# Chunk 1's token projection split into four steps and moved earlier in the slot schedule, with its squares kept in other buffers and the work around the chunk seam reordered

A Trainium2 kernel in raw Bass, reviewed for correctness before it was run.

## The reference

~~~python
import numpy as np
import jax
import jax.numpy as jnp
def _softmax(x, axis=-1):
    return jax.nn.softmax(x, axis=axis)
def _gelu(x):
    return jax.nn.gelu(x, approximate=True)
def _silu(x):
    return jax.nn.silu(x)
def _sigmoid(x):
    return jax.nn.sigmoid(x)
def _layernorm(x, axis=-1, eps=1e-05):
    m = jnp.mean(x, axis=axis, keepdims=True)
    v = jnp.var(x, axis=axis, keepdims=True)
    return (x - m) / jnp.sqrt(v + eps)
def _scatter_add(tgt, idx, src, axis=0):
    return tgt.at[idx].add(src)
def _segment_sum(src, seg, n):
    return jax.ops.segment_sum(src, seg, n)
kernel_name = 'mk_audio_tower_d1_tok_audfeat2048_r4_199ca7'
def setup_inputs(seed: int=0):
    np.random.seed(seed)
    _w = jnp.asarray
    def _rec_inputs():
        import jax
        import jax.numpy as jnp
        _rk = jax.random.key(seed)
        x = -0.000520686 + 1.00062 * jax.random.normal(jax.random.fold_in(_rk, 1), (64, 750, 1), jnp.float32)
        return x
    x = _rec_inputs()
    def _L0_tok_setup():
        import jax, jax.numpy as jnp
        import numpy as np
        PATCH_LEN = 128
        D_MODEL = 512
        BATCH = 128
        SEQ_LEN = 4096
        FEATURES = 1
        key = jax.random.key(seed)
        k1, k2, k3 = jax.random.split(key, 3)
        x = jax.random.normal(k1, (BATCH, SEQ_LEN, FEATURES), dtype=jnp.float32)
        W = jax.random.normal(k2, (D_MODEL, PATCH_LEN), dtype=jnp.float32) * (1.0 / np.sqrt(PATCH_LEN))
        b = jax.random.normal(k3, (D_MODEL,), dtype=jnp.float32) * 0.01
        return {'x': x, 'W': W, 'b': b}
    _L0_tok_all = _L0_tok_setup()
    _L0_tok_in = {k: v for k, v in _L0_tok_all.items() if k in ('W', 'b')}
    del _L0_tok_all
    def _L0_attn_setup():
        import jax, jax.numpy as jnp
        import numpy as np
        B_, L_ = (1, 256)
        D_MODEL, D_INNER, D_XB = (512, 1024, 256)
        D_STATE = 16
        DT_RANK = 128
        INTER = 2048
        EPS = 1e-05
        GC = D_INNER // D_STATE
        REP = D_INNER // D_XB
        def _rmsnorm(x, w):
            return x * jax.lax.rsqrt(jnp.mean(x * x, axis=-1, keepdims=True) + EPS) * w
        def _mamba(x, in_proj_w, dt_proj_w, dt_proj_b, A_log, D_skip, out_proj_w):
            b, l, _ = x.shape
            zxbcdt = x @ in_proj_w.T
            z = zxbcdt[..., :D_INNER]
            xv = zxbcdt[..., D_INNER:D_INNER + D_XB]
            Bm = zxbcdt[..., D_INNER + D_XB:D_INNER + 2 * D_XB]
            Cm = zxbcdt[..., D_INNER + 2 * D_XB:2 * D_INNER + 2 * D_XB]
            dt_in = zxbcdt[..., 2 * D_INNER + 2 * D_XB:]
            dt = jax.nn.softplus(dt_in @ dt_proj_w.T + dt_proj_b)
            xg = jnp.repeat(xv.reshape(b, l, D_XB // D_STATE, D_STATE), REP, axis=2)
            Bg = jnp.repeat(Bm.reshape(b, l, D_XB // D_STATE, D_STATE), REP, axis=2)
            Cg = Cm.reshape(b, l, GC, D_STATE)
            x_full = xg.reshape(b, l, D_INNER)
            A = -jnp.exp(A_log)
            dA = jnp.exp(dt[..., None] * A)
            dtx = (dt * x_full).reshape(b, l, GC, D_INNER // GC)
            dBx = (dtx[..., :, None] * Bg[..., None, :]).reshape(b, l, D_INNER, D_STATE)
            def step(h, inp):
                dA_i, dBx_i, C_i = inp
                h = dA_i * h + dBx_i
                y = jnp.einsum('bgn,bgcn->bgc', C_i, h.reshape(b, GC, D_INNER // GC, D_STATE))
                return (h, y.reshape(b, D_INNER))
            h0 = jnp.zeros((b, D_INNER, D_STATE), x.dtype)
            _, ys = jax.lax.scan(step, h0, (dA.transpose(1, 0, 2, 3), dBx.transpose(1, 0, 2, 3), Cg.transpose(1, 0, 2, 3)))
            y = ys.transpose(1, 0, 2) + D_skip * x_full
            y = y * jax.nn.silu(z)
            return y @ out_proj_w.T
        key = jax.random.key(seed)
        ks = jax.random.split(key, 8)
        s = 0.02
        return {'hidden_states': jax.random.normal(ks[0], (B_, L_, D_MODEL), jnp.float32), 'rms1_w': jnp.ones((D_MODEL,), jnp.float32), 'in_proj_w': jax.random.normal(ks[1], (2 * D_INNER + 2 * D_XB + DT_RANK, D_MODEL), jnp.float32) * s, 'dt_proj_w': jax.random.normal(ks[2], (D_INNER, DT_RANK), jnp.float32) * s, 'dt_proj_b': jax.random.normal(ks[3], (D_INNER,), jnp.float32) * 0.5 - 4.0, 'A_log': jnp.tile(jnp.log(jnp.arange(1, D_STATE + 1, dtype=jnp.float32)), (D_INNER, 1)), 'D_skip': jnp.ones((D_INNER,), jnp.float32), 'out_proj_w': jax.random.normal(ks[4], (D_MODEL, D_INNER), jnp.float32) * s, 'rms2_w': jnp.ones((D_MODEL,), jnp.float32), 'gate_w': jax.random.normal(ks[5], (INTER, D_MODEL), jnp.float32) * s, 'up_w': jax.random.normal(ks[6], (INTER, D_MODEL), jnp.float32) * s, 'down_w': jax.random.normal(ks[7], (D_MODEL, INTER), jnp.float32) * s}
    _L0_attn_all = _L0_attn_setup()
    _L0_attn_in = {k: v for k, v in _L0_attn_all.items() if k in ('rms1_w', 'in_proj_w', 'dt_proj_w', 'dt_proj_b', 'A_log', 'D_skip', 'out_proj_w', 'rms2_w', 'gate_w', 'up_w', 'down_w')}
    del _L0_attn_all
    def _L0_ffn_setup():
        import jax, jax.numpy as jnp
        import numpy as np
        DIM_IN = 512
        DIM_HIDDEN = 2048
        key = jax.random.key(seed)
        k_x, k_g, k_u, k_d = jax.random.split(key, 4)
        s_in = 1.0 / np.sqrt(DIM_IN)
        s_hid = 1.0 / np.sqrt(DIM_HIDDEN)
        x = jax.random.normal(k_x, (4, 512, DIM_IN), dtype=jnp.float32)
        w_gate = jax.random.uniform(k_g, (DIM_HIDDEN, DIM_IN), jnp.float32, -s_in, s_in)
        w_up = jax.random.uniform(k_u, (DIM_HIDDEN, DIM_IN), jnp.float32, -s_in, s_in)
        w_down = jax.random.uniform(k_d, (DIM_IN, DIM_HIDDEN), jnp.float32, -s_hid, s_hid)
        return {'x': x, 'w_gate': w_gate, 'w_up': w_up, 'w_down': w_down}
    _L0_ffn_all = _L0_ffn_setup()
    _L0_ffn_in = {k: v for k, v in _L0_ffn_all.items() if k in ('w_gate', 'w_up', 'w_down')}
    del _L0_ffn_all
    return {'x': x, 'L0_tok_W': _L0_tok_in['W'], 'L0_tok_b': _L0_tok_in['b'], 'L0_attn_rms1_w': _L0_attn_in['rms1_w'], 'L0_attn_in_proj_w': _L0_attn_in['in_proj_w'], 'L0_attn_dt_proj_w': _L0_attn_in['dt_proj_w'], 'L0_attn_dt_proj_b': _L0_attn_in['dt_proj_b'], 'L0_attn_A_log': _L0_attn_in['A_log'], 'L0_attn_D_skip': _L0_attn_in['D_skip'], 'L0_attn_out_proj_w': _L0_attn_in['out_proj_w'], 'L0_attn_rms2_w': _L0_attn_in['rms2_w'], 'L0_attn_gate_w': _L0_attn_in['gate_w'], 'L0_attn_up_w': _L0_attn_in['up_w'], 'L0_attn_down_w': _L0_attn_in['down_w'], 'L0_ffn_w_gate': _L0_ffn_in['w_gate'], 'L0_ffn_w_up': _L0_ffn_in['w_up'], 'L0_ffn_w_down': _L0_ffn_in['w_down']}
def reference(x, L0_tok_W, L0_tok_b, L0_attn_rms1_w, L0_attn_in_proj_w, L0_attn_dt_proj_w, L0_attn_dt_proj_b, L0_attn_A_log, L0_attn_D_skip, L0_attn_out_proj_w, L0_attn_rms2_w, L0_attn_gate_w, L0_attn_up_w, L0_attn_down_w, L0_ffn_w_gate, L0_ffn_w_up, L0_ffn_w_down):
    import jax
    import jax.numpy as jnp
    def _L0_tok_ref(x, W, b):
        import jax, jax.numpy as jnp
        import numpy as np
        PATCH_LEN = 128
        D_MODEL = 512
        BATCH = 128
        SEQ_LEN = 4096
        FEATURES = 1
        B, S, F = x.shape
        P = PATCH_LEN
        stride = P // 2
        starts = jnp.arange(0, S - P + 1, stride)
        idx = starts[:, None] + jnp.arange(P)
        patches = x[:, idx, :].reshape(B, starts.shape[0], P * F)
        patches = patches[:, :, :P]
        return jnp.einsum('bnp,dp->bnd', patches, W) + b
    def _L0_attn_ref(hidden_states, rms1_w, in_proj_w, dt_proj_w, dt_proj_b, A_log, D_skip, out_proj_w, rms2_w, gate_w, up_w, down_w):
        import jax, jax.numpy as jnp
        import numpy as np
        B_, L_ = (1, 256)
        D_MODEL, D_INNER, D_XB = (512, 1024, 256)
        D_STATE = 16
        DT_RANK = 128
        INTER = 2048
        EPS = 1e-05
        GC = D_INNER // D_STATE
        REP = D_INNER // D_XB
        def _rmsnorm(x, w):
            return x * jax.lax.rsqrt(jnp.mean(x * x, axis=-1, keepdims=True) + EPS) * w
        def _mamba(x, in_proj_w, dt_proj_w, dt_proj_b, A_log, D_skip, out_proj_w):
            b, l, _ = x.shape
            zxbcdt = x @ in_proj_w.T
            z = zxbcdt[..., :D_INNER]
            xv = zxbcdt[..., D_INNER:D_INNER + D_XB]
            Bm = zxbcdt[..., D_INNER + D_XB:D_INNER + 2 * D_XB]
            Cm = zxbcdt[..., D_INNER + 2 * D_XB:2 * D_INNER + 2 * D_XB]
            dt_in = zxbcdt[..., 2 * D_INNER + 2 * D_XB:]
            dt = jax.nn.softplus(dt_in @ dt_proj_w.T + dt_proj_b)
            xg = jnp.repeat(xv.reshape(b, l, D_XB // D_STATE, D_STATE), REP, axis=2)
            Bg = jnp.repeat(Bm.reshape(b, l, D_XB // D_STATE, D_STATE), REP, axis=2)
            Cg = Cm.reshape(b, l, GC, D_STATE)
            x_full = xg.reshape(b, l, D_INNER)
            A = -jnp.exp(A_log)
            dA = jnp.exp(dt[..., None] * A)
            dtx = (dt * x_full).reshape(b, l, GC, D_INNER // GC)
            dBx = (dtx[..., :, None] * Bg[..., None, :]).reshape(b, l, D_INNER, D_STATE)
            def step(h, inp):
                dA_i, dBx_i, C_i = inp
                h = dA_i * h + dBx_i
                y = jnp.einsum('bgn,bgcn->bgc', C_i, h.reshape(b, GC, D_INNER // GC, D_STATE))
                return (h, y.reshape(b, D_INNER))
            h0 = jnp.zeros((b, D_INNER, D_STATE), x.dtype)
            _, ys = jax.lax.scan(step, h0, (dA.transpose(1, 0, 2, 3), dBx.transpose(1, 0, 2, 3), Cg.transpose(1, 0, 2, 3)))
            y = ys.transpose(1, 0, 2) + D_skip * x_full
            y = y * jax.nn.silu(z)
            return y @ out_proj_w.T
        res = hidden_states
        h = _rmsnorm(hidden_states, rms1_w)
        h = res + _mamba(h, in_proj_w, dt_proj_w, dt_proj_b, A_log, D_skip, out_proj_w)
        res = h
        hn = _rmsnorm(h, rms2_w)
        mlp = jax.nn.silu(hn @ gate_w.T) * (hn @ up_w.T) @ down_w.T
        return res + mlp
    def _L0_ffn_ref(x, w_gate, w_up, w_down):
        import jax, jax.numpy as jnp
        import numpy as np
        DIM_IN = 512
        DIM_HIDDEN = 2048
        gate = jnp.einsum('bsd,hd->bsh', x, w_gate)
        up = jnp.einsum('bsd,hd->bsh', x, w_up)
        gated = jax.nn.silu(gate) * up
        return jnp.einsum('bsh,dh->bsd', gated, w_down)
    h = _L0_tok_ref(x, L0_tok_W, L0_tok_b)
    h = h + _L0_attn_ref(_layernorm(h, axis=-1), L0_attn_rms1_w, L0_attn_in_proj_w, L0_attn_dt_proj_w, L0_attn_dt_proj_b, L0_attn_A_log, L0_attn_D_skip, L0_attn_out_proj_w, L0_attn_rms2_w, L0_attn_gate_w, L0_attn_up_w, L0_attn_down_w)
    h = h + _L0_ffn_ref(_layernorm(h, axis=-1), L0_ffn_w_gate, L0_ffn_w_up, L0_ffn_w_down)
    return h
_drawn_inputs = setup_inputs
def setup_inputs(seed=0):
    import zlib
    import numpy as np
    out = dict(_drawn_inputs(seed))
    spreads = {'L0_attn_rms1_w': (1.0, 0.6), 'L0_attn_D_skip': (1.0, 0.6), 'L0_attn_rms2_w': (1.0, 0.6)}
    factors = {'L0_tok_b': 5.646,
     'L0_attn_dt_proj_w': 8.0,
     'L0_attn_dt_proj_b': 8.0,
     'L0_attn_A_log': 8.0}
    for name, (base, spread) in spreads.items():
        noise = np.random.default_rng([zlib.crc32(name.encode()), seed]).standard_normal(out[name].shape)
        drawn = base * np.exp(spread * noise) if base else spread * noise
        out[name] = jnp.asarray(drawn.astype(out[name].dtype))
    for name, factor in factors.items():
        out[name] = (out[name] * factor).astype(out[name].dtype)
    return out
~~~

## The kernel before

This version passed the check below.

Parts that the change does not touch are left out, as marked.

~~~python
from contextlib import ExitStack
import concourse.bass as bass
from concourse import mybir
F32 = mybir.dt.float32
F32R = mybir.dt.float32r
ALU = mybir.AluOpType
ACT = mybir.ActivationFunctionType
AXIS = mybir.AxisListType
P = 128
BATCH, SERIES = 64, 750
PATCH, HOP = 128, 64
STEPS = (SERIES - PATCH) // HOP + 1
D = 512
DI = 1024
XB = 256
NS = 16
HID = 2048
EPS = 1e-5
CBS = (29, 35)
NCH = len(CBS)
TS = [cb * STEPS for cb in CBS]
OFF = [sum(TS[:c]) for c in range(NCH)]
TT, TM = sum(TS), max(TS)
KD = D // P
KI = DI // P
HT = HID // P
NQ = 4
QU = NS // NQ
UNITS = KI * QU
BANK = 512
PRODUCTS = 2 * NCH * UNITS
IN_DT, IN_X, IN_B, IN_CZ = 0, 1, 3, 5
IN_TILES = 5 + 2 * KI
IN_GROUPS = [(0, 5), (5, 9), (9, 13), (13, 17), (17, 21)]
S_TOKB, S_DTB, S_DSKIP, S_W1, S_W2 = 0, 4, 12, 20, 24
S_ALOG = 28
S_PICKX = S_ALOG + KI * NS
S_IDENT = S_PICKX + P
S_COLS = S_IDENT + P
NH, NB, ND, NC = 4, 4, 4, 3
NG = 3
SUM = NG
RINGS = (NG, NG + 1, NG + ND)
WSLOT = 2 * D
KEEP_CLOCK = 14
DVE_SHARE = 6
NRAW, NW = 6, 3
HH = HT // 2
REPL = P // 8
COPIES = (REPL + NQ - 1 + NQ - 1) // NQ
SPLITS = 4 * (HH + KD)
LOADS = KD + SPLITS
def unit_of(u):
    return u // UNITS, u % UNITS // QU, u % QU
def products_through(u):
    return 2 * (u + 1)
def recurrence(u):
    return [("scan", u, 0), ("times_c", u, 0), ("scan", u, 1), ("times_c", u, 1)]
def m_steps(c):
    s = [("rms2", c)]
    for mlp in range(2):
        if mlp == 1:
            s += [("ln2_mean", c), ("ln2_var", c)]
        for half in range(2):
            s += [("gu", c, mlp, half, j) for j in range(HH)] + [("down", c, mlp, half, o) for o in range(KD)]
    return s
def outs(c):
    return [("out", c, o) for o in range(KD)]
def two_tiles(c, m):
    in_c = [("in_c", c, k) for k in (m, m + 1) if (c, k) != (0, 1)]
    return [[("dtp", c, m)] + in_c[:1], [("xs", c, m)] + in_c[1:],
            [("dtp", c, m + 1), ("xs", c, m + 1)], [("in_z", c, m), ("in_z", c, m + 1)]]
def schedule():
    slots = [(None, [("bmean", 0), ("tokc", 0), ("mean", 0), ("ln1", 0), ("rms1", 0), ("in_dt", 0), ("in_b", 0, 0), ("in_b", 0, 1),
                     ("dtp", 0, 0), ("in_c", 0, 0), ("in_x", 0, 0), ("xs", 0, 0)]),
             (None, [("in_c", 0, 1), ("in_x", 0, 1)])]
    bg = two_tiles(0, 1) + two_tiles(0, 3) + two_tiles(0, 5)
    bg[3].insert(0, ("in_z", 0, 0))
    bg += [[("dtp", 0, 7), ("in_c", 0, 7)], [("xs", 0, 7), ("in_z", 0, 7)]]
    bg += [[("tokc", 1)], [("mean", 1), ("ln1", 1)], [("rms1", 1), ("in_dt", 1), ("in_b", 1, 0)],
           [("in_x", 1, 0), ("in_b", 1, 1)], [("in_x", 1, 1)]]
    bg += two_tiles(1, 0) + two_tiles(1, 2) + two_tiles(1, 4)
    bg[-1].append(("in_z", 1, 6))
    bg.append([("dtp", 1, 6), ("xs", 1, 6)])
    assert len(bg) == UNITS
    slots += list(enumerate(bg))
    o = outs(0)
    first = [[], [("xs", 1, 7)], o[0:2], o[2:4]]
    rest, left = [], UNITS - len(first)
    for s in m_steps(0):
        rest += {"rms2": [("in_c", 1, 6), s, ("in_z", 1, 7)], "ln2_mean": [s, ("dtp", 1, 7)],
                 "ln2_var": [s, ("in_c", 1, 7)]}.get(s[0], [s])
    for u, steps in enumerate(first):
        slots.append((UNITS + u, steps))
    for u in range(left):
        slots.append((UNITS + len(first) + u, rest[len(rest) * u // left:len(rest) * (u + 1) // left]))
    slots.append((None, outs(1) + m_steps(1)))
    for i, (unit, steps) in enumerate(slots):
        if unit is not None and unit > UNITS + QU and unit % QU == 1:
            steps.insert((len(steps) + 1) // 2, ("ysum", 1, (unit - UNITS) // QU - 1))
    slots[-1][1].insert(0, ("ysum", 1, KI - 1))
    return slots
LATE = ("dtp", "xs", "in_c", "in_z", "out")
SEAM = (("in_c", 1, 6), ("in_z", 1, 7), ("dtp", 1, 7), ("in_c", 1, 7))
PLACE = {("out", 0, 2): 2, ("out", 0, 3): 2, ("rms2", 0): 2, ("ln2_mean", 0): 1, ("ln2_var", 0): 0}
def late(slots, lag, kinds=LATE):
    def lag_of(i, s):
        if i == 1:
            return min(lag, 2)
        return lag if s[0] in kinds and slots[i][0] is not None and not (s in SEAM and lag == 1) else 0
    return [(unit, [s for j in range(max(0, i - lag), i + 1) for s in slots[j][1] if lag_of(j, s) == i - j])
            for i, (unit, _) in enumerate(slots)]
def spread(many, few):
    n = max(1, len(many))
    return [x for i in range(n) for x in many[i:i + 1] + few[len(few) * i // n:len(few) * (i + 1) // n]]
def work_bank_uses():
    uses, counts, turn, ring = {}, [0] * RINGS[-1], 0, RINGS[0]
    for unit, steps in schedule():
        if unit == UNITS + 2:
            ring, turn = RINGS[1], SUM
        for s in steps:
            if s == ("out", NCH - 1, 0):
                ring = RINGS[2]
            names = {"tokc": [("tokc", s[1], k) for k in range(KD)], "rms1": [],
                     "gu": [(s, "gate"), (s, "up")]}.get(s[0], [s])
            for n in names:
                b = turn % ring
                uses[n] = (b, counts[b])
                counts[b] += 1
                turn += 1
    return uses
NORMS = [("ln1", 0), ("rms1", 0), ("ln1", 1), ("rms1", 1), ("rms2", 0), ("ln2", 0), ("rms2", 1), ("ln2", 1)]
SQUARED = [("rms2", 0), ("ln2", 0), ("rms2", 1), ("ln2", 1)]
def build(nc, patches, tok_w, small, w_in, w_dt, w_stream, out):
    slots = schedule()
    uses = work_bank_uses()
    readers = [s for _, steps in slots for s in steps if s[0] in ("out", "gu", "down")]
    load_of = {s: i for i, s in enumerate(readers)}
    split_loads = [i for i, s in enumerate(readers) if s[0] != "out" and s[1] == NCH - 1]
    split_of = {readers[i]: k for k, i in enumerate(split_loads)}
    c_dram = [nc.dram_tensor(f"c_rows{c}", (KI, COPIES * P, TS[c]), F32, kind="Internal").ap() for c in range(NCH)]
    b_dram = [nc.dram_tensor(f"b_rows{c}", (COPIES * XB, TS[c]), F32, kind="Internal").ap() for c in range(NCH)]
    with ExitStack() as ctx:
        def sb(name, shape, dtype=F32, stack=ctx):
            return stack.enter_context(nc.sbuf_tensor(name, shape, dtype))
        def sem(name):
            return ctx.enter_context(nc.semaphore(name))
# ... lines 148 to 190 left out
        work = [ctx.enter_context(nc.psum_tensor(f"work{i}", [P, BANK], F32)) for i in range(NG + 1)]
        da = ctx.enter_context(nc.psum_tensor("da", [P, 2, 2 * BANK], F32))
# ... lines 193 to 218 left out
        def bank(name):
            return banks[uses[name][0]][:, 0:TS[chunk_of(name)]]
        def chunk_of(name):
            return name[0][1] if isinstance(name[0], tuple) else name[1]
        def last_name(name):
            return (name, "up") if name[0] == "gu" else name
        def full(eng, name):
            b, n = uses[last_name(name)]
            eng.wait_ge(bank_full[b], n + 1)
        def free_of(name):
            return bank_free[uses[name][0]]
        def freed(eng, name):
            b, n = uses[name]
            eng.wait_ge(bank_free[b], n + 1)
        def small_ap(col, i):
            return sm[:, col + i:col + i + 1]
        def h(c, k):
            return h_all[:, k, OFF[c]:OFF[c] + TS[c]]
        def a(c, k):
            return a_all[:, k, OFF[c]:OFF[c] + TS[c]]
        def y_of(c, m):
            return yg[:, m, :] if c == 0 else z[:, m, 0:TS[c]]
        def tile_of(s):
            return HH * (4 * s[1] + 2 * s[2] + s[3]) + s[4]
        def down_step(half, o):
            return ("down", half // 4, half // 2 % 2, half % 2, o)
        def is_split(s):
            return s in split_of
        def split_tile(s):
            return tile_of(s) - 4 * HH * (NCH - 1)
        def gated_free(eng, n):
            if n % HH == 0 and n >= HH:
                full(eng, down_step(n // HH - 1, KD - 1))
        def on_dve(k):
            return k % DVE_SHARE == DVE_SHARE - 1
        def low_part(eng, k):
            n = len([i for i in range(k + 1) if on_dve(i) == on_dve(k)])
            eng.wait_ge(w_lo_dve if on_dve(k) else w_lo_pool, n)
        def splits_at(s):
            if s == ("out", NCH - 1, KD - 2):
                return range(NW - 1)
            if is_split(s) and split_of[s] + NW - 1 < SPLITS:
                return [split_of[s] + NW - 1]
            return []
# ... lines 263 to 266 left out
        def _(sp):
            sp.dma_start(tokw[:, :], tok_w).then_inc(tokw_loaded, 16)
            sp.dma_start(pat[:, 0:TS[0]], patches[:, 0:TS[0]]).then_inc(pat_loaded, 16)
            sp.dma_start(sm[:, :], small).then_inc(small_loaded, 16)
            for g, (lo, hi) in enumerate(IN_GROUPS):
                sp.dma_start(win[:, lo:hi, :], w_in[:, lo:hi, :]).then_inc(win_loaded[g], 16)
                if g == 0:
                    sp.dma_start(wdt[:, :], w_dt).then_inc(wdt_loaded, 16)
            sp.dma_start(pat[:, TS[0]:TT], patches[:, TS[0]:TT]).then_inc(pat_loaded, 16)
            def load_b(u):
                c, m, q = unit_of(u)
# ... lines 278 to 280 left out
                if u % UNITS == 0:
                    sp.wait_ge(b_stored, 16 * 2 * (c + 1))
                rows = b_dram[c].rearrange("(o m n) t -> m o (n t)", m=KI, n=NQ)[m, 2 * q:2 * q + 2 * REPL]
                src = rows.unsqueeze(1).to_broadcast([2 * REPL, 4, w])
# ... lines 285 to 310 left out
            for unit, steps in late(slots, 3, LATE + ("in_b",)):
                for s in steps:
                    if s[0] == "in_b":
                        c, i = s[1:]
                        freed(sp, s)
                        sp.dma_start(b_dram[c].rearrange("(k i p) t -> i p k t", p=P, i=2)[i],
                                     sq[:, 2 + i, 0:TS[c]].unsqueeze(1).to_broadcast([P, COPIES, TS[c]])).then_inc(
                                         b_stored, 16)
                    if s[0] == "in_c":
# ... lines 320 to 335 left out
            for c in range(NCH):
                for o in range(KD):
                    sp.wait_ge(final_done, KD * c + o + 1)
                    sp.dma_start(out[o * P:(o + 1) * P, OFF[c]:OFF[c] + TS[c]], h(c, o)).then_inc(out_stored, 16)
            sp.wait_ge(out_stored, 16 * NCH * KD)
        @block.gpsimd
        def _(pool):
# ... lines 343 to 346 left out
            def input_term(u):
                c, m, q = unit_of(u)
                t, n = c * KI + m, TS[c]
                if q == 0:
                    pool.wait_ge(dt_ready, t + 1)
                    freed(pool, ("xs", c, m))
                    if t >= 2:
                        pool.wait_ge(dbx_done, QU * (t - 1))
                    nc.gpsimd.tensor_tensor(dtx[:, t % 2, 0:n], dt[:, m, 0:n], xf[:, m, 0:n],
                                            ALU.mult).then_inc(dtx_done, 1)
                    pool.wait_ge(dtx_done, t + 1)
                pool.wait_ge(bb_loaded[u % NB], 16 * (u // NB + 1))
                if u >= NH:
# ... lines 360 to 362 left out
                    else:
                        pool.wait_ge(added, adds_through(v + 1 if v % QU == 0 else v))
                nc.gpsimd.tensor_tensor(hs[:, u % NH, 0:NQ * n].rearrange("p (n t) -> p n t", t=n),
                                        dtx[:, t % 2, 0:n].unsqueeze(1).to_broadcast([P, NQ, n]),
                                        bb[:, u % NB, 0:NQ * n].rearrange("p (n t) -> p n t", t=n),
                                        ALU.mult).then_inc(dbx_done, 1)
            def add_states(u):
# ... lines 370 to 385 left out
                else:
# ... lines 387 to 390 left out
                    if q == QU - 1:
                        pool.wait_ge(added, n)
                        nc.gpsimd.tensor_tensor(acc[:, 0:TS[c]], acc[:, 0:TS[c]], acc[:, TS[c]:w], ALU.add).then_inc(y_summed, 1)
            def softplus(c, m):
                i, n = KI * c + m, TS[c]
# ... lines 396 to 422 left out
        def _(act):
# ... lines 424 to 462 left out
            def hn2_high(c, mlp):
# ... lines 464 to 466 left out
                for k in range(KD):
                    act.wait_ge(norm_done, KD * v + k + 1)
                    nc.scalar.copy(hn2[:, 0, k, 0:TS[c]], sq[:, k, 0:TS[c]]).then_inc(hn2_hi, 1)
            def gated_high(n):
                act.wait_ge(gated_raw, n + 1)
                gated_free(act, n)
                if n == 4 * HH * (NCH - 1):
                    act.wait_ge(added, adds_through(NCH * UNITS - 1))
                nc.scalar.copy(gated[:, 0, n % HH, 0:TS[NCH - 1]], gated_f[:, n % 2, 0:TS[NCH - 1]]).then_inc(gated_hi, 1)
            def squares(name, c, written):
                v = SQUARED.index((name, c))
                if v == 0:
                    full(act, ("xs", NCH - 1, KI - 1))
                    act.wait_ge(b_stored, 16 * 2 * NCH)
                elif v < 3:
                    full(act, ("gu", 0, v - 1, 1, HH - 1))
                for k in range(KD):
                    act.wait_ge(written, KD * c + k + 1)
                    nc.scalar.activation(sq[:, k, 0:TS[c]], a(c, k), ACT.Square).then_inc(sq_done, 1)
            def inverse_root(s):
                v, ln = NORMS.index((s[0].split("_")[0], s[1])), rstd_ln[:, 0:TS[s[1]]]
                act.wait_ge(norm_done, KD * v)
                full(act, s)
                link(nc.scalar.activation(ln, bank(s), ACT.Ln, bias=eps_ap))
                nc.scalar.activation(bank(s), ln, ACT.Exp, scale=-0.5).then_inc(rstd_done, 1)
            def step(s):
                kind, c = s[0], s[1]
                n = TS[s[2] if kind in ("squares", "root") else c]
                if kind == "tokc":
                    if c == 0:
                        act.wait_ge(tokb_done, 1)
                    else:
                        full(act, ("xs", c - 1, KI - 1))
                        act.wait_ge(b_stored, 16 * 2 * c)
                    for k in range(KD):
                        name = ("tokc", c, k)
                        full(act, name)
                        nc.scalar.activation(a(c, k), bank(name), ACT.Identity, bias=tok_bc[:, k:k + 1]).then_inc(centered, 1)
                        nc.scalar.activation(sq[:, k, 0:n], bank(name), ACT.Square,
                                             bias=tok_bc[:, k:k + 1]).then_inc(free_of(name), 1)
                elif kind == "ln1":
                    ln, both = rstd_ln[:, 0:n], rstd[:, 0:n]
                    log_tables()
                    full(act, s)
                    link(nc.scalar.activation(both, bank(s), ACT.Ln, scale=1.0 + EPS, bias=eps_square))
                    act.wait_ge(h_done, KD * (c + 1))
                    nc.scalar.activation(bank(("mean", c)), both, ACT.Exp, scale=-0.5).then_inc(rstd_done, 1)
                    link(nc.scalar.activation(ln, bank(s), ACT.Ln, bias=eps_ap))
                    nc.scalar.activation(bank(s), ln, ACT.Exp, scale=-0.5).then_inc(rstd_done, 1)
                elif kind == "rms1":
                    return
                elif kind in ("rms2", "ln2_var"):
                    step(("squares",) + s)
                    step(("root",) + s)
                    if c == NCH - 1:
                        hn2_high(c, ("rms2", "ln2_var").index(kind))
                elif kind == "squares":
                    squares(*{"rms2": ("rms2", s[2], res_done), "ln2_var": ("ln2", s[2], centered2)}[s[1]])
                elif kind == "root":
                    log_tables()
                    inverse_root(s[1:])
                elif kind == "in_c":
                    t = KI * c + s[2]
                    if t >= 2:
                        act.wait_ge(c_stored[t % 2], 16 * (t // 2))
                    full(act, s)
                    nc.scalar.copy(c_rows[:, s[2] % 2, 0:n], bank(s)).then_inc(free_of(s), 1)
                elif kind in ("in_dt", "in_x", "in_b"):
                    dst = {"in_dt": lambda: dti[:, 0:n], "in_x": lambda: sq[:, s[2], 0:n],
                           "in_b": lambda: sq[:, 2 + s[2], 0:n]}[kind]()
                    full(act, s)
                    nc.scalar.copy(dst, bank(s)).then_inc(free_of(s), 1)
                elif kind == "xs":
                    if c >= 1:
                        act.wait_ge(y_done, KI * (c - 1) + s[2] + 1)
                    full(act, s)
                    nc.scalar.copy(xf[:, s[2], 0:n], bank(s)).then_inc(free_of(s), 1)
                elif kind == "ysum":
                    b, i = uses[s]
                    if i >= 1:
                        act.wait_ge(bank_free[b], i)
                    elif b == SUM:
                        act.wait_ge(y_done, KI)
                    freed(act, ("xs", c, s[2]))
                    nc.scalar.activation(bank(s), xf[:, s[2], 0:n], ACT.Identity,
                                         scale=small_ap(S_DSKIP, s[2])).then_inc(bank_full[b], 1)
                elif kind == "in_z":
                    if c >= 1:
                        act.wait_ge(y_done, KI * (c - 1) + s[2] + 1)
                    full(act, s)
                    use_tables("silu_and_others")
                    nc.scalar.activation(z[:, s[2], 0:n], bank(s), ACT.Silu).then_inc(free_of(s), 1)
                elif kind == "dtp":
                    step(("softplus1",) + s[1:])
                    step(("softplus2",) + s[1:])
                elif kind == "softplus1":
# ... lines 563 to 570 left out
                    full(act, s)
                    nc.scalar.activation(u, bank(s), ACT.Abs, bias=small_ap(S_DTB, m)).then_inc(sp_act, 1)
                    nc.scalar.activation(dt[:, m, 0:n], bank(s), ACT.Relu, bias=small_ap(S_DTB, m)).then_inc(free_of(s), 1)
                    act.wait_ge(sp_act, 4 * i + 1)
                    nc.scalar.activation(u, u, ACT.Exp, scale=-1.0).then_inc(sp_act, 1)
                elif kind == "softplus2":
                    i, u = KI * c + s[2], sp_u[:, 0:n]
                    log_tables()
                    act.wait_ge(sp_act, 4 * i + 2)
                    nc.scalar.activation(sp_w[:, 0:n], u, ACT.Identity, bias=1.0).then_inc(sp_act, 1)
                    act.wait_ge(sp_act, 4 * i + 3)
                    nc.scalar.activation(sp_l[:, 0:n], sp_w[:, 0:n], ACT.Ln)
                    nc.scalar.activation(sp_w[:, 0:n], sp_w[:, 0:n], ACT.Identity, bias=minus_one).then_inc(sp_act, 1)
                elif kind == "gu":
                    i, gate = tile_of(s), (s, "gate")
# ... lines 586 to 588 left out
                    if not is_split(s):
                        use_tables("exp_and_others")
                        nc.scalar.activation(th[:, i % 2, 0:n], bank(gate), ACT.Tanh, scale=0.5).then_inc(th_done, 1)
                    else:
                        use_tables("silu_and_others")
                        nc.scalar.activation(th[:, i % 2, 0:n], bank(gate), ACT.Silu).then_inc(free_of(gate), 1)
                        if s[4] >= 1:
                            gated_high(i - 1)
# ... lines 597 to 644 left out
        def _(dve):
# ... lines 646 to 653 left out
            nc.vector.memset(zeros[:, :], 0.0)
            nc.vector.memset(mean_w[:, :], 1.0 / D).then_inc(consts_done, 1)
            dve.wait_ge(tokw_loaded, 16)
            link(nc.vector.reduce_sum(w_sum, tokw[:, :], axis=AXIS.X))
            dve.wait_ge(consts_done, 1)
            link(nc.vector.tensor_scalar(tok_mean[:, :], mean_w[:, :], w_sum, None, ALU.mult))
            nc.vector.tensor_scalar(tokw[:, :], tokw[:, :], tok_mean[:, 0:1], None, ALU.subtract).then_inc(tokw_done, 1)
            full(dve, ("bmean", 0))
            link(nc.vector.reduce_sum(b_mean, banks[uses[("bmean", 0)][0]][:, 0:KD], axis=AXIS.X))
            dve.sem_inc(free_of(("bmean", 0)), 1)
            nc.vector.tensor_scalar(tok_bc, sm[:, S_TOKB:S_TOKB + KD], b_mean, None, ALU.subtract).then_inc(tokb_done, 1)
            dve.wait_ge(a_neg_exp, 1)
            nc.vector.tensor_scalar(a_neg[:, :], a_neg[:, :], -1.0, None, ALU.mult).then_inc(a_neg_done, 1)
            def scan(u, j):
                w = 2 * TS[u // UNITS]
# ... lines 669 to 681 left out
            def gate_y(t):
                c, m = t // KI, t % KI
                n = TS[c]
                if c == 0:
                    freed(dve, ("xs", c, m))
                    y = work[SUM][:, 0:n]
                    dve.wait_ge(h_summed, QU * (m + 1))
                else:
                    y = bank(("ysum", c, m))
# ... lines 691 to 695 left out
                else:
                    nc.vector.tensor_tensor(y, y, acc[:, 0:n], ALU.add).then_inc(skip_done, 1)
                dve.wait_ge(skip_done, t + 1)
                freed(dve, ("in_z", c, m))
# ... lines 700 to 703 left out
            def step(s):
# ... lines 705 to 721 left out
                if kind == "mean":
                    full(dve, s)
                    for k in range(KD):
                        dve.wait_ge(centered, KD * c + k + 1)
                        nc.vector.scalar_tensor_tensor(out=h(c, k), in0=a(c, k), scalar=b_mean, in1=bank(s),
                                                       op0=ALU.add, op1=ALU.add).then_inc(h_done, 1)
# ... lines 728 to 761 left out
                elif kind == "ln2_var":
                    v = NORMS.index(("ln2", c))
                    dve.wait_ge(rstd_done, v + 1)
                    for k in range(KD):
                        nc.vector.tensor_tensor(sq[:, k, 0:n], a(c, k), bank(s), ALU.mult).then_inc(norm_done, 1)
                    dve.wait_ge(norm_done, KD * (v + 1))
                    dve.sem_inc(free_of(s), 1)
# ... lines 769 to 775 left out
                elif kind == "gu":
# ... lines 777 to 786 left out
                    else:
# ... lines 788 to 790 left out
                        nc.vector.scalar_tensor_tensor(out=gated_n[:, j, :], in0=gate2[:, 0:n], scalar=0.5,
                                                       in1=bank((s, "up")), op0=ALU.mult, op1=ALU.mult).then_inc(gated_raw, 1)
                    if is_split(s) and j >= 1:
                        gated_low(i - 1)
# ... lines 795 to 813 left out
            def times_gate(s):
                i, n = tile_of(s), TS[s[1]]
                dve.wait_ge(th_done, i + 1)
                nc.vector.scalar_tensor_tensor(out=gate2[:, 0:n], in0=th[:, i % 2, 0:n], scalar=1.0, in1=bank((s, "gate")),
                                               op0=ALU.add, op1=ALU.mult).then_inc(free_of((s, "gate")), 1)
            def split_low(k):
                dve.wait_ge(w_hi_done, k + 1)
# ... lines 821 to 823 left out
                n = TS[NCH - 1]
                dve.wait_ge(gated_hi, i - 4 * HH * (NCH - 1) + 1)
                nc.vector.tensor_tensor(gated[:, 1, i % HH, 0:n], gated_f[:, i % 2, 0:n],
                                        gated[:, 0, i % HH, 0:n].bitcast(F32), ALU.subtract).then_inc(gated_lo, 1)
            def hn2_low(c, mlp):
                n = TS[c]
                for k in range(KD):
                    dve.wait_ge(hn2_hi, KD * mlp + k + 1)
                    nc.vector.tensor_tensor(hn2[:, 1, k, 0:n], sq[:, k, 0:n], hn2[:, 0, k, 0:n].bitcast(F32),
                                            ALU.subtract).then_inc(hn2_lo, 1)
            for i, (unit, steps) in enumerate(late(slots, 1)):
                parts = []
                if unit is not None:
                    parts = recurrence(unit)
                    if unit % QU == 1 and unit > QU:
                        parts.append(("gate", unit // QU - 1))
                if i == len(slots) - 1:
                    parts = [("gate", NCH * KI - 1)]
                others = []
                for s in steps:
                    if s[0] == "ysum":
                        continue
                    others += [("times_gate", s)] if s[0] == "gu" and not is_split(s) else []
                    others += [s] + [("split_low", k) for k in splits_at(s) if on_dve(k)]
                if unit is not None:
                    for s in reversed([s for s in others if s in PLACE]):
                        parts.insert(PLACE[s], s)
                    others = [s for s in others if s not in PLACE]
                    order = spread(parts, [s for s in others if s[0] != "dtp"]) + [s for s in others if s[0] == "dtp"]
                else:
                    order = parts + others
                for s in order:
                    step(s)
        @block.tensor
        def _(pe):
            def product(name, pairs, n=None):
                b, i = uses[name]
                if i >= 1:
                    pe.wait_ge(bank_free[b], i)
# ... lines 863 to 871 left out
                last.then_inc(bank_full[b], 1)
            def state_sum(u):
                c, m, q = unit_of(u)
                n = TS[c]
# ... lines 876 to 889 left out
            def gate_or_up(s, i):
                c, n = s[1], TS[s[1]]
                name = (s, ("gate", "up")[i])
                first = s[3:] == (0, 0) and i == 0
                if is_split(s):
                    if i == 0:
                        low_part(pe, split_of[s])
                    ready = [(hn2_lo, KD * s[2] + k + 1) if first else () for k in range(KD)]
                    product(name, [x for k in range(KD) for x in
                                   split_products(split_weights(s, KD * i + k), [hn2[:, j, k, 0:n] for j in range(2)],
                                                  *ready[k])])
                else:
                    load, v = load_of[s], NORMS.index((("rms2", "ln2")[s[2]], c))
                    if i == 0:
                        pe.wait_ge(w_loaded[load % NRAW], 16 * (load // NRAW + 1))
                    ready = [(norm_done, KD * v + k + 1) if first else () for k in range(KD)]
                    product(name, [(wraw[:, load % NRAW, (KD * i + k) * P:(KD * i + k + 1) * P], sq[:, k, 0:n], *ready[k])
                                   for k in range(KD)])
            def step(s):
                kind, c = s[0], s[1]
                n = TS[c]
                if kind == "bmean":
                    pe.wait_ge(consts_done, 1)
                    pe.wait_ge(small_loaded, 16)
                    product(s, [(mean_w[:, :], sm[:, S_TOKB:S_TOKB + KD])], KD)
                elif kind == "tokc":
                    pe.wait_ge(pat_loaded, 16 * (c + 1))
                    pe.wait_ge(tokw_done, 1)
                    for k in range(KD):
                        product(("tokc", c, k), [(tokw[:, k * P:(k + 1) * P], pat[:, OFF[c]:OFF[c] + n])])
                elif kind == "mean":
                    product(s, [(tok_mean[:, :], pat[:, OFF[c]:OFF[c] + n])])
                elif kind == "ln1":
                    product(s, [(mean_w[:, :], sq[:, k, 0:n], free_of(("tokc", c, k)), uses[("tokc", c, k)][1] + 1)
                                for k in range(KD)])
                elif kind == "ln2_mean":
                    product(s, [(mean_w[:, :], h(c, k), h1_done, KD * c + k + 1) for k in range(KD)])
                elif kind in ("ln2_var", "rms2"):
                    v = SQUARED.index((kind.split("_")[0], c))
                    product(s, [(mean_w[:, :], sq[:, k, 0:n], sq_done, KD * v + k + 1) for k in range(KD)])
                    if c == NCH - 1:
                        pe.wait_ge(c_times, PRODUCTS)
                        keep_clock()
                elif kind in ("in_dt", "in_x", "in_b", "in_c", "in_z"):
                    t = {"in_dt": IN_DT, "in_x": IN_X + s[-1], "in_b": IN_B + s[-1], "in_c": IN_CZ + 2 * s[-1],
                         "in_z": IN_CZ + 2 * s[-1] + 1}[kind]
                    v = NORMS.index(("ln1", c))
                    if c == 0:
                        for g, (lo, hi) in enumerate(IN_GROUPS):
                            if lo <= t < hi:
                                pe.wait_ge(win_loaded[g], 16)
                    ready = [(norm_done, KD * v + k + 1) if kind == "in_dt" else () for k in range(KD)]
                    product(s, [(win[:, t, k * P:(k + 1) * P], hn[:, k, 0:n], *ready[k]) for k in range(KD)])
                elif kind == "dtp":
                    if c == 0 and s[2] == 0:
                        pe.wait_ge(wdt_loaded, 16)
                    freed(pe, ("in_dt", c))
# ... lines 947 to 949 left out
                elif kind == "xs":
                    m = s[2]
                    freed(pe, ("in_x", c, m // 4))
                    rows = slice(32 * (m % 4), 32 * (m % 4) + 32)
                    product(s, [(sm[rows, S_PICKX:S_PICKX + P], sq[rows, m // 4, 0:n])])
                elif kind == "out":
                    i = load_of[s]
                    pe.wait_ge(w_loaded[i % NRAW], 16 * (i // NRAW + 1))
                    ready = [(y_done, KI * c + m + 1) if s[2] == 0 else () for m in range(KI)]
                    product(s, [(wraw[:, i % NRAW, m * P:(m + 1) * P], y_of(c, m), *ready[m]) for m in range(KI)])
                elif kind == "gu":
                    gate_or_up(s, 0)
                    gate_or_up(s, 1)
                elif kind == "down" and not is_split(s):
                    i, done = load_of[s], HH * (4 * c + 2 * s[2] + s[3])
                    pe.wait_ge(w_loaded[i % NRAW], 16 * (i // NRAW + 1))
                    ready = [(gated_raw, done + k + 1) if s[4] == 0 else () for k in range(HH)]
                    product(s, [(wraw[:, i % NRAW, k * P:(k + 1) * P], gated_n[:, k, :], *ready[k]) for k in range(HH)])
                elif kind == "down":
                    done = HH * (2 * s[2] + s[3])
                    low_part(pe, split_of[s])
                    ready = [(gated_lo, done + k + 1) if s[4] == 0 else () for k in range(HH)]
                    product(s, [x for k in range(HH) for x in
                                split_products(split_weights(s, k), [gated[:, j, k, 0:n] for j in range(2)], *ready[k])])
            for unit, steps in slots:
                n = 0 if unit is not None and unit % QU == 1 else (len(steps) + 1) // 2
                for s in steps[:n]:
                    step(s)
                if unit is not None and 2 <= unit <= UNITS:
                    state_sum(unit - 2)
                for s in steps[n:]:
                    step(s)
                if unit == UNITS:
                    state_sum(UNITS - 1)
def kernel(**inputs):
    import numpy as np
    import concourse.bacc as bacc
    from concourse.bass_utils import run_bass_kernel_spmd
    g = {k: np.asarray(v) for k, v in inputs.items()}
    f = np.float32
    def cols(v, n):
        return v.reshape(n, P).T
    part, ng = np.arange(P), P // NS
    chan = np.concatenate([m * P + NS * (part % ng) + part // ng for m in range(KI)])
    c_row = (np.arange(NQ)[:, None, None] * NQ + NS * np.arange(ng)[:, None] + np.arange(NQ)).reshape(P)
    b_row = (np.arange(NQ)[:, None, None, None] * NQ + NS * (2 * np.arange(KI)[:, None] + np.arange(2)[:, None, None])
             + np.arange(NQ)).reshape(XB)
    state = NQ * ((np.arange(NS) // NQ + part[:, None] // ng) % NQ) + np.arange(NS) % NQ
    x = g["x"][:, :, 0]
    starts = [i * HOP for i in range(STEPS)]
    pat = np.stack([x[:, s:s + PATCH] for s in starts], 1).reshape(BATCH * STEPS, PATCH).T
    wi = g["L0_attn_in_proj_w"]
    z0, x0, b0, c0, d0 = 0, DI, DI + XB, DI + 2 * XB, 2 * DI + 2 * XB
# ... lines 1003 to 1008 left out
    small = np.concatenate([
        cols(g["L0_tok_b"], KD), cols(g["L0_attn_dt_proj_b"][chan], KI), cols(g["L0_attn_D_skip"][chan], KI),
        cols(g["L0_attn_rms1_w"], KD), cols(g["L0_attn_rms2_w"], KD),
        np.take_along_axis(g["L0_attn_A_log"][chan].reshape(KI, P, NS), state[None], 2).transpose(1, 0, 2).reshape(P, KI * NS), pick_x, np.eye(P, dtype=f)], 1)
    def mlp(gate, up, down):
        gt = gate.T.reshape(KD, P, HT, P).transpose(2, 1, 0, 3).reshape(HT, P, D)
        ut = up.T.reshape(KD, P, HT, P).transpose(2, 1, 0, 3).reshape(HT, P, D)
# ... lines 1016 to 1026 left out
    aps = [nc.dram_tensor(k, v.shape, mybir.dt.from_np(v.dtype), kind="ExternalInput").ap() for k, v in arrays.items()]
    out = nc.dram_tensor("out", (D, BATCH * STEPS), F32, kind="ExternalOutput").ap()
# ... lines 1029 to 1032 left out
~~~

## The change

The patch-token projection becomes one step per 128-feature tile, so chunk 1's four tiles can start beside the last input tiles of chunk 0 instead of in a slot of their own. Its squares go to `th` and `acc`, which chunk 0's recurrence does not need, so `sq` stays valid for the late `xs` product; the waits that guarded `sq` move to `in_x` and `in_b`, and `in_dt` gets a wait for `dti`. The slot that this frees separates `dtp` and `xs` of chunk 1's tile 6. TensorE then takes state sums first around the seam, and VectorE gates chunk 0's last tile earlier.

~~~diff
--- before.py
+++ after.py
@@ -63,26 +63,29 @@
             s += [("ln2_mean", c), ("ln2_var", c)]
         for half in range(2):
             s += [("gu", c, mlp, half, j) for j in range(HH)] + [("down", c, mlp, half, o) for o in range(KD)]
     return s
+def tokens(c):
+    return [("tok", c, k) for k in range(KD)]
 def outs(c):
     return [("out", c, o) for o in range(KD)]
 def two_tiles(c, m):
     in_c = [("in_c", c, k) for k in (m, m + 1) if (c, k) != (0, 1)]
     return [[("dtp", c, m)] + in_c[:1], [("xs", c, m)] + in_c[1:],
             [("dtp", c, m + 1), ("xs", c, m + 1)], [("in_z", c, m), ("in_z", c, m + 1)]]
 def schedule():
-    slots = [(None, [("bmean", 0), ("tokc", 0), ("mean", 0), ("ln1", 0), ("rms1", 0), ("in_dt", 0), ("in_b", 0, 0), ("in_b", 0, 1),
+    slots = [(None, [("bmean", 0), *tokens(0), ("mean", 0), ("ln1", 0), ("rms1", 0), ("in_dt", 0), ("in_b", 0, 0), ("in_b", 0, 1),
                      ("dtp", 0, 0), ("in_c", 0, 0), ("in_x", 0, 0), ("xs", 0, 0)]),
              (None, [("in_c", 0, 1), ("in_x", 0, 1)])]
     bg = two_tiles(0, 1) + two_tiles(0, 3) + two_tiles(0, 5)
     bg[3].insert(0, ("in_z", 0, 0))
-    bg += [[("dtp", 0, 7), ("in_c", 0, 7)], [("xs", 0, 7), ("in_z", 0, 7)]]
-    bg += [[("tokc", 1)], [("mean", 1), ("ln1", 1)], [("rms1", 1), ("in_dt", 1), ("in_b", 1, 0)],
-           [("in_x", 1, 0), ("in_b", 1, 1)], [("in_x", 1, 1)]]
+    bg[-1].append(("in_z", 0, 7))
+    t = tokens(1)
+    bg += [[("in_c", 0, 7), ("dtp", 0, 7)] + t[:1], [("xs", 0, 7)] + t[1:], [("mean", 1), ("ln1", 1)],
+           [("rms1", 1), ("in_dt", 1), ("in_b", 1, 0)], [("in_x", 1, 0), ("in_b", 1, 1)], [("in_x", 1, 1)]]
     bg += two_tiles(1, 0) + two_tiles(1, 2) + two_tiles(1, 4)
     bg[-1].append(("in_z", 1, 6))
-    bg.append([("dtp", 1, 6), ("xs", 1, 6)])
+    bg += [[("dtp", 1, 6)], [("xs", 1, 6)]]
     assert len(bg) == UNITS
     slots += list(enumerate(bg))
     o = outs(0)
     first = [[], [("xs", 1, 7)], o[0:2], o[2:4]]
@@ -120,10 +123,9 @@
             ring, turn = RINGS[1], SUM
         for s in steps:
             if s == ("out", NCH - 1, 0):
                 ring = RINGS[2]
-            names = {"tokc": [("tokc", s[1], k) for k in range(KD)], "rms1": [],
-                     "gu": [(s, "gate"), (s, "up")]}.get(s[0], [s])
+            names = {"rms1": [], "gu": [(s, "gate"), (s, "up")]}.get(s[0], [s])
             for n in names:
                 b = turn % ring
                 uses[n] = (b, counts[b])
                 counts[b] += 1
@@ -235,8 +237,12 @@
         def h(c, k):
             return h_all[:, k, OFF[c]:OFF[c] + TS[c]]
         def a(c, k):
             return a_all[:, k, OFF[c]:OFF[c] + TS[c]]
+        def token_square(c, k):
+            if c == 0:
+                return sq[:, k, 0:TS[c]]
+            return (th[:, k, :] if k < 2 else acc[:, (k - 2) * TM:(k - 1) * TM])[:, 0:TS[c]]
         def y_of(c, m):
             return yg[:, m, :] if c == 0 else z[:, m, 0:TS[c]]
         def tile_of(s):
             return HH * (4 * s[1] + 2 * s[2] + s[3]) + s[4]
@@ -491,20 +497,16 @@
                 nc.scalar.activation(bank(s), ln, ACT.Exp, scale=-0.5).then_inc(rstd_done, 1)
             def step(s):
                 kind, c = s[0], s[1]
                 n = TS[s[2] if kind in ("squares", "root") else c]
-                if kind == "tokc":
-                    if c == 0:
+                if kind == "tok":
+                    k = s[2]
+                    if (c, k) == (0, 0):
                         act.wait_ge(tokb_done, 1)
-                    else:
-                        full(act, ("xs", c - 1, KI - 1))
-                        act.wait_ge(b_stored, 16 * 2 * c)
-                    for k in range(KD):
-                        name = ("tokc", c, k)
-                        full(act, name)
-                        nc.scalar.activation(a(c, k), bank(name), ACT.Identity, bias=tok_bc[:, k:k + 1]).then_inc(centered, 1)
-                        nc.scalar.activation(sq[:, k, 0:n], bank(name), ACT.Square,
-                                             bias=tok_bc[:, k:k + 1]).then_inc(free_of(name), 1)
+                    full(act, s)
+                    nc.scalar.activation(a(c, k), bank(s), ACT.Identity, bias=tok_bc[:, k:k + 1]).then_inc(centered, 1)
+                    nc.scalar.activation(token_square(c, k), bank(s), ACT.Square,
+                                         bias=tok_bc[:, k:k + 1]).then_inc(free_of(s), 1)
                 elif kind == "ln1":
                     ln, both = rstd_ln[:, 0:n], rstd[:, 0:n]
                     log_tables()
                     full(act, s)
@@ -533,8 +535,14 @@
                     nc.scalar.copy(c_rows[:, s[2] % 2, 0:n], bank(s)).then_inc(free_of(s), 1)
                 elif kind in ("in_dt", "in_x", "in_b"):
                     dst = {"in_dt": lambda: dti[:, 0:n], "in_x": lambda: sq[:, s[2], 0:n],
                            "in_b": lambda: sq[:, 2 + s[2], 0:n]}[kind]()
+                    if c >= 1 and kind == "in_x":
+                        full(act, ("xs", c - 1, KI - 1))
+                    if c >= 1 and kind == "in_b":
+                        act.wait_ge(b_stored, 16 * 2 * c)
+                    if c >= 1 and kind == "in_dt":
+                        full(act, ("dtp", c - 1, KI - 1))
                     full(act, s)
                     nc.scalar.copy(dst, bank(s)).then_inc(free_of(s), 1)
                 elif kind == "xs":
                     if c >= 1:
@@ -835,9 +843,9 @@
                 parts = []
                 if unit is not None:
                     parts = recurrence(unit)
                     if unit % QU == 1 and unit > QU:
-                        parts.append(("gate", unit // QU - 1))
+                        parts.insert(2 if unit == UNITS + 1 else len(parts), ("gate", unit // QU - 1))
                 if i == len(slots) - 1:
                     parts = [("gate", NCH * KI - 1)]
                 others = []
                 for s in steps:
@@ -911,17 +919,16 @@
                 if kind == "bmean":
                     pe.wait_ge(consts_done, 1)
                     pe.wait_ge(small_loaded, 16)
                     product(s, [(mean_w[:, :], sm[:, S_TOKB:S_TOKB + KD])], KD)
-                elif kind == "tokc":
+                elif kind == "tok":
                     pe.wait_ge(pat_loaded, 16 * (c + 1))
                     pe.wait_ge(tokw_done, 1)
-                    for k in range(KD):
-                        product(("tokc", c, k), [(tokw[:, k * P:(k + 1) * P], pat[:, OFF[c]:OFF[c] + n])])
+                    product(s, [(tokw[:, s[2] * P:(s[2] + 1) * P], pat[:, OFF[c]:OFF[c] + n])])
                 elif kind == "mean":
                     product(s, [(tok_mean[:, :], pat[:, OFF[c]:OFF[c] + n])])
                 elif kind == "ln1":
-                    product(s, [(mean_w[:, :], sq[:, k, 0:n], free_of(("tokc", c, k)), uses[("tokc", c, k)][1] + 1)
+                    product(s, [(mean_w[:, :], token_square(c, k), free_of(("tok", c, k)), uses[("tok", c, k)][1] + 1)
                                 for k in range(KD)])
                 elif kind == "ln2_mean":
                     product(s, [(mean_w[:, :], h(c, k), h1_done, KD * c + k + 1) for k in range(KD)])
                 elif kind in ("ln2_var", "rms2"):
@@ -971,17 +978,17 @@
                     ready = [(gated_lo, done + k + 1) if s[4] == 0 else () for k in range(HH)]
                     product(s, [x for k in range(HH) for x in
                                 split_products(split_weights(s, k), [gated[:, j, k, 0:n] for j in range(2)], *ready[k])])
             for unit, steps in slots:
-                n = 0 if unit is not None and unit % QU == 1 else (len(steps) + 1) // 2
+                n = 0 if unit is not None and (unit % QU == 1 or UNITS - 2 <= unit <= UNITS) else (len(steps) + 1) // 2
                 for s in steps[:n]:
                     step(s)
                 if unit is not None and 2 <= unit <= UNITS:
                     state_sum(unit - 2)
+                if unit == UNITS:
+                    state_sum(UNITS - 1)
                 for s in steps[n:]:
                     step(s)
-                if unit == UNITS:
-                    state_sum(UNITS - 1)
 def kernel(**inputs):
     import numpy as np
     import concourse.bacc as bacc
     from concourse.bass_utils import run_bass_kernel_spmd
~~~

## The check

The check is the build for the chip, then a run in the instruction-level simulator with its race detector on. The run must end, and the outputs must be finite and agree with the reference within bounds. The ways it can end:

A. it passes
B. a data race: two accesses to the same memory (SBUF, PSUM or DRAM) that nothing orders, a PSUM bank conflict among them
C. a semaphore race: a wait that different increments can meet, or an increment or clear that is not ordered with a wait and can change what the wait sees
D. deadlock or hang: instructions wait on each other for ever, whether the build finds the cycle, the simulator stops, or the run times out
E. NaN or inf turns up in an output or on the way
F. wrong values: finite, but they differ from the reference by more than the check allows
G. a read of memory that was never written or still holds another tile's data, or an access out of bounds
H. the build refuses the kernel: no space, an operand or instruction that the hardware rules do not allow, or a check of the builder such as low-precision accumulation
I. the chip stops the program with an error

## The review, before the run

**Shape of the schedule.** `bg` is now 12 + 6 + 12 + 2 = 32 = `UNITS`, so the assert holds. The changed slots up to unit 14 are:
- unit 11: `in_z05, in_z06, in_z07`
- unit 12: `in_c07, dtp07, tok10`
- unit 13: `xs07, tok11, tok12, tok13`
- unit 14: `mean1, ln1`

**Work banks, the riskiest part.** Until `UNITS + 2` the ring is `RINGS[0]` = 3, and `b = turn % ring` follows schedule order. With `in_c07` in bank x, the assignment is:
- `dtp07` x+1, `tok10` x+2
- `xs07` x, `tok11` x+1, `tok12` x+2, `tok13` x

On TensorE, `product` for `tok13` therefore waits until `xs07` has left bank x. Only ScalarE frees it, with `nc.scalar.copy(xf[...], bank(s)).then_inc(free_of(s), 1)`.

ScalarE's loop is not shown, so its order must be inferred.
- `LATE` holds `xs` and `in_z`. No visible SP or VectorE step consumes them, while ScalarE does.
- `SEAM` exempts `in_c` and `in_z` steps exactly when `lag == 1`.
- The rule for slot 1 also delays `in_x`, which ScalarE copies out.
- In the old version a lag of 2 would already have locked: `tokc` would run before `xs07`, and its second tile needed that bank.

All of this points to `late(slots, 1)` on ScalarE.

With that lag, `xs` is late and `tok` is not in `LATE`. ScalarE's order becomes:
- unit 12: `in_z05..07`, `tok10`
- unit 13: `in_c07`, `dtp07`, `tok11`, `tok12`, `tok13`
- unit 14: `xs07`, `ln1`

Unit 12 just fits, with three products in three banks. In unit 13, ScalarE stops at `full(act, s)` for `tok13`. TensorE cannot start `tok13` before `xs07` is freed, and that copy stands behind `tok13` in ScalarE's in-order queue. Each engine waits for the other.

The old code had `[xs07, in_z07]` in one slot and `tokc` in the next. The late steps therefore came first and ring order was kept. If ScalarE actually runs without lag, the cycle is absent.

**Token squares.** Chunk 1 writes `th[:, 0:2]` and two `TM`-wide parts of `acc`. In the visible code `th` is otherwise used only by `gu`, and `acc` only by chunk 1's state sums and gating. `ln1` waits on each token's `free_of`, incremented by the Square itself. The slices are 350 wide. The allocations of `th` and `acc` are hidden, so aliasing remains a small risk.

**`sq` reuse.** `in_x` of chunk 1 waits for the `xs07` product, and `in_b` waits for `b_stored` 32, which is both chunk 0 stores. These are the old guards moved to the new first writers. Safe.

**`dti`.** `in_dt` waits for the `dtp07` product. Safe.

**Semaphore counts.** `centered` still rises four times per chunk. `tokb_done` is awaited once, before chunk 0's first token. `pat_loaded` is awaited at 16 and 32. Bank counts come from the same `uses` table on every engine.

**TensorE order at the seam.** Unit 32 has no steps, so moving `state_sum(UNITS - 1)` changes nothing there. Units 30 and 31 run `state_sum(28)` and `state_sum(29)` before `dtp16` and `xs16`. Those sums need VectorE work from one or two units earlier. Safe.

**Earlier gate.** At unit 33, gate 7 needs `h_summed` 32, given by `state_sum(31)` in slot 32, and that needs only unit 31's products. No cycle. `xs17` still waits for `y_done` 8.

**Numerics.** The same products and biases are computed; only order and storage differ.

**Least trust:** unit 13, `[("xs", 0, 7)] + t[1:]`, which puts one late step and three immediate steps on three banks.

A 18%, B 4%, C 1%, D 72%, E 1%, F 1%, G 1%, H 1%, I 1%

Forecast: D

## The result

The version deadlocked.

~~~text
DeadlockException: Deadlock detected!
simulate(): machine quiescent with 17 timeline(s) still parked — deadlock:
  core 0 I-154: parked on SemWait { wait: SyncWait { sync_type: semaphore, id: 166, ant_name: Some("c_times"), wait_mode: sem_ge_imm, wait_value: Some(30), wait_reg: None }, receive_overhead_ns: 0 }
  core 0 I-1592: parked on SemWait { wait: SyncWait { sync_type: semaphore, id: 141, ant_name: Some("bank_full2"), wait_mode: sem_ge_imm, wait_value: Some(16), wait_reg: None }, receive_overhead_ns: 8 }
  core 0 I-1593: parked on DeviceAcquire { device: Engine { engine: Activation, component: WAIT_STAGE }, role: OTHER, parts: DeviceParts { mask: 65535, mode: 0 } }
  core 0 I-1595: parked on DeviceAcquire { device: Engine { engine: Activation, component: WAIT_STAGE }, role: OTHER, parts: DeviceParts { mask: 65535, mode: 0 } }
  core 0 I-3200: parked on SemWait { wait: SyncWait { sync_type: semaphore, id: 164, ant_name: Some("da_done"), wait_mode: sem_ge_imm, wait_value: Some(30), wait_reg: None }, receive_overhead_ns: 7 }
  core 0 I-3202: parked on DeviceAcquire { device: Engine { engine: DVE, component: WAIT_STAGE }, role: OTHER, parts: DeviceParts { mask: 65535, mode: 0 } }
  core 0 I-4823: parked on DeviceAcquire { device: Engine { engine: PE, component: WAIT_STAGE }, role: OTHER, parts: DeviceParts { mask: 65535, mode: 0 } }
  core 0 I-4823: parked on SemWait { wait: SyncWait { sync_type: semaphore, id: 148, ant_name: Some("bank_free2"), wait_mode: sem_ge_imm, wait_value: Some(15), wait_reg: None }, receive_overhead_ns: 29 }
  core 0 I-4825: parked on DeviceAcquire { device: Engine { engine: PE, component: WAIT_STAGE }, role: OTHER, parts: DeviceParts { mask: 65535, mode: 0 } }
  core 0 I-4827: parked on DeviceAcquire { device: Engine { engine: PE, component: WAIT_STAGE }, role: OTHER, parts: DeviceParts { mask: 65535, mode: 0 } }
  core 0 I-708: parked on SemWait { wait: SyncWait { sync_type: semaphore, id: 169, ant_name: Some("h_summed"), wait_mode: sem_ge_imm, wait_value: Some(13), wait_reg: None }, receive_overhead_ns: 35 }
  core 0 I-710: parked on DeviceAcquire { device: Engine { engine: Pool, component: WAIT_STAGE }, role: OTHER, parts: DeviceParts { mask: 65535, mode: 0 } }
  Core 0: PE waits for ACT, ACT waits for PE.
  Core 0: PE is stuck at I-4823 (Matmult, kernel.py:879): bank_free2 (Sem148) is 14 and must be >= 15. ACT I-1593 (Activation, kernel.py:507) would add 1, but comes 1 instruction after I-1592, where ACT is stuck; 48 more instructions would add to it.
[cut]
~~~

## The repair

A later version passed the same check. Against the failing version:

~~~diff
--- before.py
+++ after.py
@@ -73,20 +73,19 @@
     return [[("dtp", c, m)] + in_c[:1], [("xs", c, m)] + in_c[1:],
             [("dtp", c, m + 1), ("xs", c, m + 1)], [("in_z", c, m), ("in_z", c, m + 1)]]
 def schedule():
     slots = [(None, [("bmean", 0), *tokens(0), ("mean", 0), ("ln1", 0), ("rms1", 0), ("in_dt", 0), ("in_b", 0, 0), ("in_b", 0, 1),
                      ("dtp", 0, 0), ("in_c", 0, 0), ("in_x", 0, 0), ("xs", 0, 0)]),
              (None, [("in_c", 0, 1), ("in_x", 0, 1)])]
     bg = two_tiles(0, 1) + two_tiles(0, 3) + two_tiles(0, 5)
     bg[3].insert(0, ("in_z", 0, 0))
     bg[-1].append(("in_z", 0, 7))
-    t = tokens(1)
-    bg += [[("in_c", 0, 7), ("dtp", 0, 7)] + t[:1], [("xs", 0, 7)] + t[1:], [("mean", 1), ("ln1", 1)],
+    bg += [[("in_c", 0, 7), ("dtp", 0, 7), ("xs", 0, 7)], tokens(1), [("mean", 1), ("ln1", 1)],
            [("rms1", 1), ("in_dt", 1), ("in_b", 1, 0)], [("in_x", 1, 0), ("in_b", 1, 1)], [("in_x", 1, 1)]]
     bg += two_tiles(1, 0) + two_tiles(1, 2) + two_tiles(1, 4)
     bg[-1].append(("in_z", 1, 6))
     bg += [[("dtp", 1, 6)], [("xs", 1, 6)]]
     assert len(bg) == UNITS
     slots += list(enumerate(bg))
     o = outs(0)
     first = [[], [("xs", 1, 7)], o[0:2], o[2:4]]
     rest, left = [], UNITS - len(first)
~~~

## Why

The fault is the split of `tokens(1)` over two slots next to a late step:

`bg += [[("in_c", 0, 7), ("dtp", 0, 7)] + t[:1], [("xs", 0, 7)] + t[1:], ...`

`work_bank_uses` gives banks in schedule order over a ring of three (`b = turn % ring`). Counted from turn 0, slots 0 and 1 take turns 0 to 15 and units 0 to 11 take turns 16 to 40. The next turns are:

- unit 12: `in_c07` 41 (bank 2, use 13), `dtp07` 42 (bank 0), `tok10` 43 (bank 1)
- unit 13: `xs07` 44 (bank 2, use 14), `tok11` 45 (bank 0), `tok12` 46 (bank 1), `tok13` 47 (bank 2, use 15)

TensorE walks `slots` with no lag. In unit 13 its order is `xs07`, `tok11`, `tok12`, `tok13`. Before use 15 of bank 2, `product` executes `pe.wait_ge(bank_free[b], i)` with i = 15. That needs `xs07`, use 14, to be copied out by ScalarE.

`xs` is in `LATE` and `tok` is not. With a lag of one slot, ScalarE's order is `in_c07`, `dtp07`, `tok11`, `tok12`, `tok13` in unit 13, and only then `xs07` in unit 14. `full(act, s)` for `tok13` waits for `bank_full2` >= 16.

So TensorE's `tok13` product waits for ScalarE's `xs07` copy. That copy stands behind ScalarE's `tok13` activation, which waits for TensorE's `tok13` product.

The message carries these numbers. TensorE is stuck with "bank_free2 (Sem148) is 14 and must be >= 15", and I-1592 is parked on `bank_full2` at 16. The value 14 means that `in_c07`, use 13, had been freed and `xs07` had not. By the diff's line numbers, kernel.py:507 is the Square of `tok`. The tool names I-1593 only as the next increment in ScalarE's order; it frees use 15 itself, so the missing increment is the later `xs07` copy.

At least one of the other waits fits this. `h_summed` needs 13, and `state_sum(12)` stands in TensorE's slot for unit 14, behind the stuck product. The lines that raise `h_summed`, `da_done` and `c_times` are left out: one `h_summed` per state sum is inferred from `dve.wait_ge(h_summed, QU * (m + 1))`, and the waits at 30 are read here as consequences.

The repair changes one place:

`bg += [[("in_c", 0, 7), ("dtp", 0, 7), ("xs", 0, 7)], tokens(1), ...`

Now all three late steps sit one slot before the tokens, so ScalarE's unit 13 starts with `in_c07`, `dtp07`, `xs07` and then runs the four tokens. The turns become `xs07` 43 (bank 1) and `tok10` to `tok13` 44 to 47. `tok10` follows `in_c07` in bank 2, `tok11` follows `dtp07` in bank 0, `tok12` follows `xs07` in bank 1, and `tok13` follows `tok10` in bank 2. Each predecessor is ahead on ScalarE, so the cycle is gone. This is a cure: no wait or check was weakened. Turn 48 onward keeps its banks.

`token_square`, the guards on `in_x`, `in_b` and `in_dt`, the earlier gate and the new `state_sum` order are unchanged in the version that passed. They are not the cause.

ScalarE's main loop is not printed, so the lag of one is inferred. With no lag, `xs07` would be freed before `tok13`. With a lag of two, ScalarE would stop at `tok10`, ahead of `in_z05` to `in_z07`, and TensorE at `in_c07`, which needs `in_z05` out of bank 2. Only a lag of one, among these, gives the tool's bank and values.

## On a chip

It would hang on a chip as well, though no chip run is shown. The cycle lies in the kernel's own semaphore waits; the Trainium skill, "PSUM — Partial Sum Buffer", says that ScalarE's queue is strict FIFO and that matmuls start and complete in program order, so neither engine can pass its stuck instruction.

## The review in hindsight

The review was right in letter and place. The deciding step was to write the bank of each step in units 12 and 13 beside ScalarE's order under `late`: "TensorE cannot start `tok13` before `xs07` is freed, and that copy stands behind `tok13` in ScalarE's in-order queue." The tool stopped on exactly that tile.

The lag on ScalarE was the one link that could not be read, and the review reached it by reasoning: `xs` and `in_z` are in `LATE`, `SEAM` has an exemption for `lag == 1`, and a lag of two would already have locked the old order. The remaining doubt was stated openly as "If ScalarE actually runs without lag, the cycle is absent."

The places it closed as safe, namely the `sq` and `dti` guards, the `state_sum` order and the earlier gate, are unchanged in the version that passed, and so are the token squares, on which it left a small risk. Counting absolute turns would have given bank 2, uses 14 and 15, in advance, but the relative letters were enough.

## What to carry to other kernels

Where buffers are handed out in one order and an engine frees them in another, write both orders side by side for every slot that is changed. With a ring of three banks filled in order by one engine, a step whose evacuation is delayed must not be followed by a third or later allocation that the same in-order engine drains ahead of it. When one step is split into several that can mix with delayed steps, count turn, bank and use number for each piece. Then check that each piece's predecessor in its bank is freed earlier in the freeing engine's own order.
